# Two residual linear layers with per-sample LoRA adapters, in split float32r

A Trainium2 kernel in raw Bass, and a series of changes to it. Each change is traced through the code, then its result is given.

Each of four 512-token chunks passes through two layers; the tensor engine builds every output tile from three float32r products of high and low halves, plus a stacked low-rank product through bank `pl`. SP loads each numbered item into a raw slot and stores results from `zt`; ScalarE's `high` writes the rounded half, VectorE's `lows` writes the remainder, and `s_hi` and `s_lo` count items in order. VectorE adds the residual, and in layer 1 the bias, to each PSUM tile, and the result is either split for layer 1 or written to `zt`. The lists `sp`, `act` and `dve` are sorted by positions on one scale, on which each phase takes 216 units. Semaphores written by hand order everything: a load waits on `s_lo` for its slot, and a write to `zt` waits on `s_zo` for the earlier store.

## The reference

~~~python
import numpy as np
import jax
import jax.numpy as jnp
def _softmax(x, axis=-1):
    return jax.nn.softmax(x, axis=axis)
def _gelu(x):
    return jax.nn.gelu(x, approximate=True)
def _silu(x):
    return jax.nn.silu(x)
def _sigmoid(x):
    return jax.nn.sigmoid(x)
def _layernorm(x, axis=-1, eps=1e-05):
    m = jnp.mean(x, axis=axis, keepdims=True)
    v = jnp.var(x, axis=axis, keepdims=True)
    return (x - m) / jnp.sqrt(v + eps)
def _scatter_add(tgt, idx, src, axis=0):
    return tgt.at[idx].add(src)
def _segment_sum(src, seg, n):
    return jax.ops.segment_sum(src, seg, n)
kernel_name = 'mk_cond_resid_d2_seqx_r4_ffe75e'
def setup_inputs(seed: int=0):
    np.random.seed(seed)
    _w = jnp.asarray
    def _rec_inputs():
        import jax
        import jax.numpy as jnp
        _rk = jax.random.key(seed)
        x = -0.000125 + 0.9999 * jax.random.normal(jax.random.fold_in(_rk, 1), (8, 256, 1024), jnp.float32)
        _lenS = 256 - jax.random.randint(jax.random.fold_in(_rk, 7), (8,), 0, max(1, 256 // 4) + 1, jnp.int32)
        _lenS2 = 256 - jax.random.randint(jax.random.fold_in(_rk, 8), (8,), 0, max(1, 256 // 4) + 1, jnp.int32)
        itok_B_0_2 = jax.random.randint(jax.random.fold_in(_rk, 11), (8,), 0, 3, jnp.int32)
        itok_B_0_23 = jax.random.randint(jax.random.fold_in(_rk, 12), (8,), 0, 24, jnp.int32)
        return (x, itok_B_0_2, itok_B_0_23)
    x, itok_B_0_2, itok_B_0_23 = _rec_inputs()
    def _L0_cond_setup():
        import jax, jax.numpy as jnp
        import numpy as np
        B, S, D_IN, D_OUT = (4, 512, 1024, 1024)
        R, NUM_LABELERS = (32, 5)
        LORA_SCALING = 16 / 32
        key = jax.random.key(seed)
        k1, k2, k3, k4, k5 = jax.random.split(key, 5)
        x = jax.random.normal(k1, (B, S, D_IN), dtype=jnp.float32)
        labeler_index = jax.random.randint(k2, (B,), 0, NUM_LABELERS, dtype=jnp.int64)
        W = jax.random.normal(k3, (D_OUT, D_IN), dtype=jnp.float32) * 0.02
        lora_A = jax.random.normal(k4, (NUM_LABELERS, D_IN, R), dtype=jnp.float32) * 0.02
        lora_B_w = jax.random.normal(k5, (D_OUT, R), dtype=jnp.float32) * 0.02
        return {'x': x, 'labeler_index': labeler_index, 'W': W, 'lora_A': lora_A, 'lora_B_w': lora_B_w}
    _L0_cond_all = _L0_cond_setup()
    _L0_cond_in = {k: v for k, v in _L0_cond_all.items() if k in ('W', 'lora_A', 'lora_B_w')}
    del _L0_cond_all
    def _L1_cond_setup():
        import jax, jax.numpy as jnp
        import numpy as np
        R = 16
        ALPHA = 32
        SCALING = ALPHA / R
        SLOTS = 32
        IN_F = 1024
        OUT_F = 1024
        B, T = (8, 256)
        key = jax.random.key(seed)
        k1, k2, k3, k4, k5, k6 = jax.random.split(key, 6)
        x = jax.random.normal(k1, (B, T, IN_F), dtype=jnp.float32)
        adapter_mapping = jax.random.randint(k2, (B,), 0, SLOTS, dtype=jnp.int32)
        W = jax.random.normal(k3, (OUT_F, IN_F), dtype=jnp.float32) * 0.02
        b = jax.random.normal(k4, (OUT_F,), dtype=jnp.float32) * 0.02
        lora_As = jax.random.normal(k5, (SLOTS, IN_F, R), dtype=jnp.float32) * 0.02
        lora_Bs = jax.random.normal(k6, (SLOTS, R, OUT_F), dtype=jnp.float32) * 0.02
        return {'x': x, 'adapter_mapping': adapter_mapping, 'W': W, 'b': b, 'lora_As': lora_As, 'lora_Bs': lora_Bs}
    _L1_cond_all = _L1_cond_setup()
    _L1_cond_in = {k: v for k, v in _L1_cond_all.items() if k in ('W', 'b', 'lora_As', 'lora_Bs')}
    del _L1_cond_all
    return {'x': x, 'itok_B_0_2': itok_B_0_2, 'itok_B_0_23': itok_B_0_23, 'L0_cond_W': _L0_cond_in['W'], 'L0_cond_lora_A': _L0_cond_in['lora_A'], 'L0_cond_lora_B_w': _L0_cond_in['lora_B_w'], 'L1_cond_W': _L1_cond_in['W'], 'L1_cond_b': _L1_cond_in['b'], 'L1_cond_lora_As': _L1_cond_in['lora_As'], 'L1_cond_lora_Bs': _L1_cond_in['lora_Bs']}
def reference(x, itok_B_0_2, itok_B_0_23, L0_cond_W, L0_cond_lora_A, L0_cond_lora_B_w, L1_cond_W, L1_cond_b, L1_cond_lora_As, L1_cond_lora_Bs):
    import jax
    import jax.numpy as jnp
    def _L0_cond_ref(x, labeler_index, W, lora_A, lora_B_w):
        import jax, jax.numpy as jnp
        import numpy as np
        B, S, D_IN, D_OUT = (4, 512, 1024, 1024)
        R, NUM_LABELERS = (32, 5)
        LORA_SCALING = 16 / 32
        base = jnp.einsum('bsi,oi->bso', x, W)
        labelers_A = lora_A[labeler_index]
        low = jnp.einsum('bsi,bir->bsr', x, labelers_A)
        delta = jnp.einsum('bsr,or->bso', low, lora_B_w) * LORA_SCALING
        return base + delta
    def _L1_cond_ref(x, adapter_mapping, W, b, lora_As, lora_Bs):
        import jax, jax.numpy as jnp
        import numpy as np
        R = 16
        ALPHA = 32
        SCALING = ALPHA / R
        SLOTS = 32
        IN_F = 1024
        OUT_F = 1024
        B, T = (8, 256)
        base_out = jnp.einsum('bti,oi->bto', x, W) + b
        A = lora_As[adapter_mapping]
        Bm = lora_Bs[adapter_mapping]
        lora_h = jnp.einsum('bti,bir->btr', x, A)
        lora_out = jnp.einsum('btr,bro->bto', lora_h, Bm)
        return base_out + lora_out * SCALING
    x = x + _L0_cond_ref(x, itok_B_0_2, L0_cond_W, L0_cond_lora_A, L0_cond_lora_B_w)
    x = x + _L1_cond_ref(x, itok_B_0_23, L1_cond_W, L1_cond_b, L1_cond_lora_As, L1_cond_lora_Bs)
    return x
_drawn_inputs = setup_inputs
def setup_inputs(seed=0):
    import zlib
    import numpy as np
    out = dict(_drawn_inputs(seed))
    spreads = {}
    factors = {'L1_cond_b': 5.047}
    for name, (base, spread) in spreads.items():
        noise = np.random.default_rng([zlib.crc32(name.encode()), seed]).standard_normal(out[name].shape)
        drawn = base * np.exp(spread * noise) if base else spread * noise
        out[name] = jnp.asarray(drawn.astype(out[name].dtype))
    for name, factor in factors.items():
        out[name] = (out[name] * factor).astype(out[name].dtype)
    return out
~~~

## The kernel

This version passes the check below.

~~~python
from contextlib import ExitStack
import concourse.bass as bass
from concourse import mybir
ACT = mybir.ActivationFunctionType
ALU = mybir.AluOpType
F32 = mybir.dt.float32
F32R = mybir.dt.float32r
NC = 4
T = 512
NK = 8
NO = 8
R = 32
NB = 7
NR = 4
NZ = 2
WARM = 9
SCALE = (16.0 / 32.0, 32.0 / 16.0)
def pe_program():
    prog, pos = [], 0.0
    tile_end, la_end, start = {}, {}, {}
    def put(entry, cost):
        nonlocal pos
        prog.append(entry)
        pos += cost
    for ph in range(2 * NC):
        start[ph] = pos
        first = 4 if ph == 0 else 0
        mains = [(o, k) for k in range(NK) for o in range(first)]
        mains += [(o, k) for o in range(first, NO) for k in range(NK)]
        at_a = NK * max(first, 1) - 1
        waiting, ready = [], None
        for i, (o, k) in enumerate(mains):
            for j in range(3):
                put(("mm", ph, o, k, j), 1)
            if i == at_a:
                for n in range(NK):
                    for j in range(2):
                        put(("la", ph, n, j), 1)
                la_end[ph] = pos
                ready = i + 4
            if k == NK - 1:
                waiting.append(o)
            if ready is not None and i >= ready:
                for x in waiting:
                    put(("lb", ph, x), 1)
                    tile_end[ph * NO + x] = pos
                waiting = []
        assert not waiting
    return prog, tile_end, la_end, start
def bass_two_lora_layers(nc, x, lab0, lab1, w0, a0, b0, w1, bias, a1, b1, out):
    prog, tile_end, la_end, start = pe_program()
    w_d = (w0, w1)
    items = []
    for k in range(NK):
        items += [("x", 0, k), ("w", 0, k, 0)]
        if k == 1:
            items.append(("a", 0))
        if k == 4:
            items += [("b", 0, 0), ("b", 0, 1)]
    items += [("w", 0, k, 1) for k in range(NK)]
    items += [("w", 1, k, h) for h in range(2) for k in range(NK)]
    items = [((0.78 * n - 1.8) / 0.216, it) for n, it in enumerate(items)]
    early = len(items)
    assert items[-1][0] < start[1]
    for c in range(NC):
        s0, s1 = start[2 * c], start[2 * c + 1]
        late = 150 if c == 0 else 90
        items.append((s0 + late, ("a", 2 * c + 1)))
        items += [(s0 + late + 6 + 4 * h, ("b", 2 * c + 1, h)) for h in range(2)]
        if c + 1 < NC:
            items += [(s1 + 20 + 6 * k, ("x", c + 1, k)) for k in range(NK)]
            items.append((s1 + 90, ("a", 2 * c + 2)))
    items.sort(key=lambda e: e[0])
    number = {it: n for n, (_, it) in enumerate(items)}
    slot_of = [n % (NR + NZ) if n < early else n % NR for n in range(len(items))]
    last_in = [max([m for m in range(n) if slot_of[m] == slot_of[n]], default=None) for n in range(len(items))]
    ctx = ExitStack()
    with ctx:
        def sb(name, shape, dt):
            return ctx.enter_context(nc.sbuf_tensor(name, shape, dt))
        def sem(name):
            return ctx.enter_context(nc.semaphore(name))
        wh = [sb(f"wh{l}", [128, NK, 1024], F32R) for l in range(2)]
        wl = [sb(f"wl{l}", [128, NK, 1024], F32R) for l in range(2)]
        vh = [sb(f"vh{l}", [128, NK, T], F32R) for l in range(2)]
        vl = [sb(f"vl{l}", [128, NK, T], F32R) for l in range(2)]
        astk = sb("astk", [128, 2, NK, 4, R], F32R)
        bstk = [sb(f"bstk{l}", [128, 1024], F32R) for l in range(2)]
        pstk = sb("pstk", [128, T], F32R)
        slots = [sb(f"raw{i}", [128, 512], F32) for i in range(NR + NZ)]
        raw = [slots[i] for i in slot_of]
        zt = slots[NR:]
        bias_t = sb("bias_t", [128, NO], F32)
        ps = [ctx.enter_context(nc.psum_tensor(f"ps{i}", [128, 512], F32)) for i in range(8)]
        pl = ps[7]
        s_raw = [sem(f"s_raw{i}") for i in range(NR + NZ)]
        s_con = sem("s_con")
        s_hi = sem("s_hi")
        s_lo = sem("s_lo")
        s_mm = sem("s_mm")
        s_la = sem("s_la")
        s_ph = sem("s_ph")
        s_w0 = sem("s_w0")
        s_w1 = sem("s_w1")
        s_az = sem("s_az")
        s_pl = sem("s_pl")
        s_t = sem("s_t")
        s_y = sem("s_y")
        s_yh = sem("s_yh")
        s_ev = sem("s_ev")
        s_zo = [sem(f"s_zo{i}") for i in range(NZ)]
        def dmas(it):
            return {"x": 1, "w": 1, "a": 2}.get(it[0]) or (4 if it[1] % 2 == 0 else 8)
        landed, total = [], [0] * (NR + NZ)
        for n, (_, it) in enumerate(items):
            total[slot_of[n]] += 16 * dmas(it)
            landed.append(total[slot_of[n]])
        def wait_raw(eng, n):
            eng.wait_ge(s_raw[slot_of[n]], landed[n])
        def raw_a(n, l):
            r = R if l == 0 else R // 2
            return raw[n][:, 0:2 * NK * r].rearrange("p (b k r) -> p b k r", b=2, k=NK)
        def tile_of(ph, o):
            return ph * NO + o
        sp, act, dve = [], [], []
        def load(n, it):
            def emit(eng):
                if last_in[n] is not None:
                    eng.wait_ge(s_lo, last_in[n] + 1)
                slot, done = raw[n], s_raw[slot_of[n]]
                if it[0] == "x":
                    eng.dma_start(slot[:, :], x[it[1], it[2]]).then_inc(done, 16)
                elif it[0] == "w":
                    eng.dma_start(slot[:, :], w_d[it[1]][it[2], it[3]]).then_inc(done, 16)
                elif it[0] == "a":
                    c, l = divmod(it[1], 2)
                    labels, table, top = ((lab0, a0, 4), (lab1, a1, 31))[l]
                    dst = raw_a(n, l)
                    for b in range(2):
                        v = eng.value_load(labels[:, 2 * c + b:2 * c + b + 1], min_val=0, max_val=top)
                        src = table[bass.ds(v, 1)].rearrange("s p f -> (s p) f")
                        eng.dma_start(dst[:, b].rearrange("p k r -> p (k r)"), src).then_inc(done, 16)
                else:
                    c, l = divmod(it[1], 2)
                    h = it[2]
                    if l == 0:
                        for q in range(4):
                            eng.dma_start(slot[q * R:(q + 1) * R, :], b0[h]).then_inc(done, 16)
                        return
                    for b in range(2):
                        v = eng.value_load(lab1[:, 2 * c + b:2 * c + b + 1], min_val=0, max_val=31)
                        src = b1[bass.ds(v, 1), h].rearrange("s r f -> (s r) f")
                        for q in range(4):
                            p = q * R + b * R // 2
                            eng.dma_start(slot[p:p + R // 2, :], src).then_inc(done, 16)
            return emit
        def parts(n, it):
            if it[0] == "x":
                return raw[n][:, :], vh[0][:, it[2], :], vl[0][:, it[2], :], 1.0
            if it[0] == "w":
                o = slice(512 * it[3], 512 * (it[3] + 1))
                return raw[n][:, :], wh[it[1]][:, it[2], o], wl[it[1]][:, it[2], o], 1.0
            l = it[1] % 2
            o = slice(512 * it[2], 512 * (it[2] + 1))
            return raw[n][:, :], bstk[l][:, o], bstk[l][:, o], SCALE[l]
        def a_groups(n, l):
            if l == 0:
                return [(raw_a(n, l).rearrange("p b k r -> p (b k) r"),
                         astk[:, :, :, :, :].rearrange("p b k q r -> p (b k) q r"))]
            r = R // 2
            return [(raw_a(n, l)[:, b], astk[:, b, :, :, b * r:(b + 1) * r]) for b in range(2)]
        def high(n, it):
            def emit(eng):
                wait_raw(eng, n)
                if it[0] == "x" and it[1] > 0:
                    eng.wait_ge(s_ev, tile_of(2 * it[1] - 1, 0))
                if it[0] == "b" and it[1] > 1:
                    eng.wait_ge(s_mm, tile_of(it[1] - 1, 0))
                if it[0] != "a":
                    src, hi, _, scale = parts(n, it)
                    eng.activation(hi, src, ACT.Copy, scale=scale).then_inc(s_hi, 1)
                    return
                if it[1] > 0:
                    eng.wait_ge(s_la, it[1])
                else:
                    eng.wait_ge(s_w1, 1)
                if it[1] % 2:
                    eng.wait_ge(s_az, it[1] // 2 + 1)
                for src, dst in a_groups(n, it[1] % 2):
                    m, r = src.shape[1], src.shape[2]
                    ins = eng.activation(dst[:, :, 0:3, :], src.unsqueeze(2).to_broadcast([128, m, 3, r]), ACT.Copy)
                ins.then_inc(s_hi, 1)
            return emit
        def lows(n, it):
            def emit(eng):
                eng.wait_ge(s_hi, n + 1)
                if it[0] == "a":
                    for src, dst in a_groups(n, it[1] % 2):
                        ins = eng.tensor_tensor(dst[:, :, 3, :], src, dst[:, :, 0, :].bitcast(F32), ALU.subtract)
                    ins.then_inc(s_lo, 1)
                    return
                src, hi, lo, scale = parts(n, it)
                if it[0] != "b":
                    eng.tensor_tensor(lo, src, hi.bitcast(F32), ALU.subtract).then_inc(s_lo, 1)
                    return
                rows = slice(2 * R, 3 * R)
                eng.scalar_tensor_tensor(out=lo[rows], in0=src[rows], scalar=scale, in1=hi[rows].bitcast(F32),
                                         op0=ALU.mult, op1=ALU.subtract).then_inc(s_lo, 1)
            return emit
        for n, (p, it) in enumerate(items):
            sp.append((p - 40, load(n, it)))
            act.append((p, high(n, it)))
            dve.append((p + 1.5, lows(n, it)))
        def high_p(ph):
            def emit(eng):
                eng.wait_ge(s_la, ph + 1)
                eng.activation(pstk[:, :], pl[:, :], ACT.Copy).then_inc(s_ph, 1)
            return emit
        def low_p(ph):
            def emit(eng):
                eng.wait_ge(s_ph, ph + 1)
                eng.tensor_tensor(pstk[R:2 * R, :], pl[R:2 * R, :], pstk[R:2 * R, :].bitcast(F32),
                                  ALU.subtract).then_inc(s_pl, 1)
            return emit
        for ph in range(2 * NC):
            act.append((la_end[ph] + 0.5, high_p(ph)))
            dve.append((la_end[ph] + 3.5, low_p(ph)))
        def first_add(g):
            ph, o = divmod(g, NO)
            l = ph % 2
            def emit(eng):
                eng.wait_ge(s_mm, g + 1)
                bank = ps[g % NB]
                if l == 0:
                    eng.tensor_tensor(bank[:, :], bank[:, :], vl[0][:, o, :].bitcast(F32),
                                      ALU.add).then_inc(s_t, 1)
                else:
                    if g == NO:
                        eng.wait_ge(s_con, 16)
                    eng.scalar_tensor_tensor(out=bank[:, :], in0=bank[:, :], scalar=bias_t[:, o:o + 1],
                                             in1=vl[1][:, o, :].bitcast(F32), op0=ALU.add,
                                             op1=ALU.add).then_inc(s_t, 1)
            return emit
        def blocks0(g):
            return (g // (2 * NO)) * NO + g % NO
        def second_add(g):
            ph, o = divmod(g, NO)
            n = blocks0(g)
            def emit(eng):
                eng.wait_ge(s_t, g + 1)
                bank = ps[g % NB]
                if ph % 2 == 0:
                    eng.tensor_tensor(bank[:, :], bank[:, :], vh[0][:, o, :].bitcast(F32),
                                      ALU.add).then_inc(s_y, 1)
                else:
                    if n >= NZ:
                        eng.wait_ge(s_zo[n % NZ], 16 * (n // NZ))
                    eng.tensor_tensor(zt[n % NZ][:, :], bank[:, :], vh[1][:, o, :].bitcast(F32),
                                      ALU.add).then_inc(s_ev, 1)
            return emit
        def high_y(g):
            o = g % NO
            def emit(eng):
                eng.wait_ge(s_y, blocks0(g) + 1)
                eng.activation(vh[1][:, o, :], ps[g % NB][:, :], ACT.Copy).then_inc(s_yh, 1)
            return emit
        def low_y(g):
            o = g % NO
            def emit(eng):
                eng.wait_ge(s_yh, blocks0(g) + 1)
                eng.tensor_tensor(vl[1][:, o, :], ps[g % NB][:, :], vh[1][:, o, :].bitcast(F32),
                                  ALU.subtract).then_inc(s_ev, 1)
            return emit
        def store(g):
            n = blocks0(g)
            def emit(eng):
                eng.wait_ge(s_ev, g + 1)
                eng.dma_start(out[g // (2 * NO), g % NO], zt[n % NZ][:, :]).then_inc(s_zo[n % NZ], 16)
            return emit
        free_at = 0.0
        for g in range(2 * NC * NO):
            e = max(tile_end[g], free_at)
            free_at = e + 8
            dve.append((e + 0.5, first_add(g)))
            dve.append((e + 3.5, second_add(g)))
            if (g // NO) % 2 == 0:
                act.append((e + 6.0, high_y(g)))
                dve.append((e + 8.4, low_y(g)))
            else:
                sp.append((e + 7.0, store(g)))
        for queue in (sp, act, dve):
            queue.sort(key=lambda e: e[0])
        with nc.Block() as block:
            @block.sync
            def _(eng):
                for n, (_, emit) in enumerate(sp):
                    if n == 3:
                        eng.dma_start(bias_t[:, :], bias).then_inc(s_con, 16)
                    emit(eng)
                for i in range(NZ):
                    eng.wait_ge(s_zo[i], 16 * (NC * NO // NZ))
            @block.scalar
            def _(eng):
                for _, emit in act:
                    emit(eng)
            @block.vector
            def _(eng):
                eng.memset(astk[:, 0, 0:4].rearrange("p k q r -> p (k q r)").bitcast(F32), 0.0).then_inc(s_w0, 1)
                for _, emit in dve:
                    emit(eng)
            @block.gpsimd
            def _(eng):
                for c in range(NC):
                    eng.wait_ge(s_la, 2 * c + 1)
                    for b in range(2):
                        r = R // 2
                        ins = eng.memset(astk[:, b, :, :, (1 - b) * r:(2 - b) * r].bitcast(F32), 0.0)
                    ins.then_inc(s_az, 1)
            @block.tensor
            def _(eng):
                eng.wait_ge(s_w0, 1)
                for i in range(WARM):
                    ins = eng.matmul(pl[:, :], astk[:, 0, 0].rearrange("p q r -> p (q r)"),
                                     astk[:, 0, 0:4].rearrange("p k q r -> p (k q r)"), start=True, stop=True)
                ins.then_inc(s_w1, 1)
                for entry in prog:
                    kind, ph = entry[0], entry[1]
                    c, l = divmod(ph, 2)
                    if kind == "mm":
                        _, _, o, k, j = entry
                        g = tile_of(ph, o)
                        wn = number["w", l, k, o // 4]
                        if j == 0:
                            if k == 0 and g >= NB:
                                eng.wait_ge(s_ev, g - NB + 1)
                            if c == 0:
                                eng.wait_ge(s_hi, wn + 1)
                            if l == 0:
                                eng.wait_ge(s_hi, number["x", c, k] + 1)
                            else:
                                eng.wait_ge(s_ev, tile_of(ph - 1, k) + 1)
                        elif j == 1 and l == 0:
                            eng.wait_ge(s_lo, number["x", c, k] + 1)
                        elif j == 2 and c == 0:
                            eng.wait_ge(s_lo, wn + 1)
                        w = (wl if j == 2 else wh)[l][:, k, 128 * o:128 * (o + 1)]
                        v = (vl if j == 1 else vh)[l][:, k, :]
                        eng.matmul(ps[g % NB][:, :], w, v, start=(k == 0 and j == 0), stop=False)
                    elif kind == "la":
                        _, _, k, j = entry
                        if k == 0 and j == 0:
                            eng.wait_ge(s_lo, number["a", ph] + 1)
                            if ph:
                                eng.wait_ge(s_pl, ph)
                        for b in range(2):
                            cols = slice(b * T // 2, (b + 1) * T // 2)
                            ins = eng.matmul(pl[:, cols], astk[:, b, k].rearrange("p q r -> p (q r)"),
                                             (vl if j else vh)[l][:, k, cols], start=(k == 0 and j == 0 and b == 0),
                                             stop=(k == NK - 1 and j == 1), skip_group_check=True)
                        if k == NK - 1 and j == 1:
                            ins.then_inc(s_la, 1)
                    else:
                        o = entry[2]
                        eng.wait_ge(s_pl, ph + 1)
                        if l == 1 or c == 0:
                            eng.wait_ge(s_lo, number["b", ph, o // 4] + 1)
                        eng.matmul(ps[tile_of(ph, o) % NB][:, :], bstk[l][:, 128 * o:128 * (o + 1)], pstk[:, :],
                                   start=False, stop=True).then_inc(s_mm, 1)
def kernel(x, itok_B_0_2, itok_B_0_23, L0_cond_W, L0_cond_lora_A, L0_cond_lora_B_w,
           L1_cond_W, L1_cond_b, L1_cond_lora_As, L1_cond_lora_Bs):
    import numpy as np
    import concourse.bacc as bacc
    from concourse.bass_utils import run_bass_kernel_spmd
    def weights(w):
        w = np.asarray(w).reshape(2, 512, NK, 128)
        return np.ascontiguousarray(w.transpose(2, 0, 3, 1))
    def down(a, r):
        a = np.asarray(a)
        n = a.shape[0]
        return np.ascontiguousarray(a.reshape(n, NK, 128, r).transpose(0, 2, 1, 3)).reshape(n, 128, NK * r)
    xs = np.asarray(x).reshape(NC, T, NK, 128)
    lora_b0 = np.asarray(L0_cond_lora_B_w).reshape(2, 512, 32)
    lora_b1 = np.asarray(L1_cond_lora_Bs).reshape(32, 16, 2, 512)
    arrays = {
        "x": np.ascontiguousarray(xs.transpose(0, 2, 3, 1)),
        "lab0": np.ascontiguousarray(itok_B_0_2).reshape(1, 8),
        "lab1": np.ascontiguousarray(itok_B_0_23).reshape(1, 8),
        "w0": weights(L0_cond_W),
        "a0": down(L0_cond_lora_A, 32),
        "b0": np.ascontiguousarray(lora_b0.transpose(0, 2, 1)),
        "w1": weights(L1_cond_W),
        "bias": np.ascontiguousarray(np.asarray(L1_cond_b).reshape(NO, 128).T),
        "a1": down(L1_cond_lora_As, 16),
        "b1": np.ascontiguousarray(lora_b1.transpose(0, 2, 1, 3)),
    }
    nc = bacc.Bacc("TRN2", target_bir_lowering=False, num_devices=1, dynamic_dma_scratch_size=1024)
    args = {n: nc.dram_tensor(f"in_{n}", a.shape, mybir.dt.from_np(a.dtype), kind="ExternalInput").ap()
            for n, a in arrays.items()}
    out = nc.dram_tensor("out_z", (NC, NO, 128, T), F32, kind="ExternalOutput").ap()
    bass_two_lora_layers(nc, **args, out=out)
    r = run_bass_kernel_spmd(nc, [{f"in_{n}": a for n, a in arrays.items()}], core_ids=[0])
    z = np.asarray(r.results[0]["out_z"])
    return np.ascontiguousarray(z.transpose(0, 3, 1, 2)).reshape(8, 256, 1024)
~~~

## The check

Each version is built for the chip and then run in the instruction-level simulator with its race detector on. The run must end, and the outputs must be finite and agree with the reference within bounds. A version can fail by a data race (a PSUM bank conflict among them), a semaphore race, a deadlock, NaN or inf, wrong values, a read of memory that it has not written, or a refusal by the build. The simulator fills memory that was never written with NaN and refuses most reads of bytes that still belong to an earlier tile.

## Change 1, to the kernel above

~~~diff
--- before.py
+++ after.py
@@ -95,6 +95,7 @@
         pl = ps[7]
         s_raw = [sem(f"s_raw{i}") for i in range(NR + NZ)]
         s_con = sem("s_con")
+        s_lab = sem("s_lab")
         s_hi = sem("s_hi")
         s_lo = sem("s_lo")
         s_mm = sem("s_mm")
@@ -110,7 +111,7 @@
         s_ev = sem("s_ev")
         s_zo = [sem(f"s_zo{i}") for i in range(NZ)]
         def dmas(it):
-            return {"x": 1, "w": 1, "a": 2}.get(it[0]) or (4 if it[1] % 2 == 0 else 8)
+            return {"x": 1, "w": 1, "a": 2}.get(it[0]) or (1 if it[1] % 2 == 0 else 8)
         landed, total = [], [0] * (NR + NZ)
         for n, (_, it) in enumerate(items):
             total[slot_of[n]] += 16 * dmas(it)
~~~

The change lowers the DMA count that `dmas` returns for layer-0 `b` items from four to one and creates a semaphore `s_lab`. Two things are to be checked: whether `landed[n]` equals the sum of the increments that `load` has put on `s_raw` by the end of item n, and whether the kernel's waits and increments remain complete with `s_lab` declared.

For a layer-0 `b` item, `load` runs `for q in range(4):` and ends each `eng.dma_start(slot[q * R:(q + 1) * R, :], b0[h])` with `.then_inc(done, 16)`, so the item adds 64. `("b", 0, 0)` is item 11 and uses slot 11 % 6 = 5, after item 5, which added 16. The slot's true total is 80, while `landed[11]` is now 16 + 16 = 32.

`high` for item 11 calls `wait_raw`, a wait for 32 on the sixth member of `s_raw`. SP waits once on `s_lo` and then issues the four DMAs with no wait between them. The Trainium skill's page "DMA: Bandwidth & Descriptors" says such transfers complete without FIFO order, so any of them can supply the 16 that reaches 32, and the other row groups can still be in flight. Item 12 in slot 0 has the same fault, 48 against 96, but stands later in `act`.

`s_lab = sem("s_lab")` only creates a semaphore, and nothing waits on it. The wait of item 11 is a semaphore race.

Verdict: it fails with a semaphore race.

Result: the version failed with a semaphore race.

~~~text
SemaphoreRace: Activation (I-925) waits for semaphore $105 s_raw5 >= 32, which can be met by SP (I-103) (incremented it to 32) and also by SP (I-106) (incremented it to 80): on hardware the wait may pass after either.
~~~

## Change 2, to the kernel above

~~~diff
--- before.py
+++ after.py
@@ -13,7 +13,6 @@
 NB = 7
 NR = 4
 NZ = 2
-WARM = 9
 SCALE = (16.0 / 32.0, 32.0 / 16.0)
 def pe_program():
     prog, pos = [], 0.0
@@ -59,8 +58,7 @@
             items += [("b", 0, 0), ("b", 0, 1)]
     items += [("w", 0, k, 1) for k in range(NK)]
     items += [("w", 1, k, h) for h in range(2) for k in range(NK)]
-    items = [((0.78 * n - 1.8) / 0.216, it) for n, it in enumerate(items)]
-    early = len(items)
+    items = [(3.5 * (n - 2), it) for n, it in enumerate(items)]
     assert items[-1][0] < start[1]
     for c in range(NC):
         s0, s1 = start[2 * c], start[2 * c + 1]
@@ -72,8 +70,6 @@
             items.append((s1 + 90, ("a", 2 * c + 2)))
     items.sort(key=lambda e: e[0])
     number = {it: n for n, (_, it) in enumerate(items)}
-    slot_of = [n % (NR + NZ) if n < early else n % NR for n in range(len(items))]
-    last_in = [max([m for m in range(n) if slot_of[m] == slot_of[n]], default=None) for n in range(len(items))]
     ctx = ExitStack()
     with ctx:
         def sb(name, shape, dt):
@@ -87,21 +83,18 @@
         astk = sb("astk", [128, 2, NK, 4, R], F32R)
         bstk = [sb(f"bstk{l}", [128, 1024], F32R) for l in range(2)]
         pstk = sb("pstk", [128, T], F32R)
-        slots = [sb(f"raw{i}", [128, 512], F32) for i in range(NR + NZ)]
-        raw = [slots[i] for i in slot_of]
-        zt = slots[NR:]
+        raw = [sb(f"raw{i}", [128, 512], F32) for i in range(NR)]
+        zt = [sb(f"zt{i}", [128, T], F32) for i in range(NZ)]
         bias_t = sb("bias_t", [128, NO], F32)
         ps = [ctx.enter_context(nc.psum_tensor(f"ps{i}", [128, 512], F32)) for i in range(8)]
         pl = ps[7]
-        s_raw = [sem(f"s_raw{i}") for i in range(NR + NZ)]
+        s_raw = [sem(f"s_raw{i}") for i in range(NR)]
         s_con = sem("s_con")
         s_hi = sem("s_hi")
         s_lo = sem("s_lo")
         s_mm = sem("s_mm")
         s_la = sem("s_la")
         s_ph = sem("s_ph")
-        s_w0 = sem("s_w0")
-        s_w1 = sem("s_w1")
         s_az = sem("s_az")
         s_pl = sem("s_pl")
         s_t = sem("s_t")
@@ -111,23 +104,23 @@
         s_zo = [sem(f"s_zo{i}") for i in range(NZ)]
         def dmas(it):
             return {"x": 1, "w": 1, "a": 2}.get(it[0]) or (4 if it[1] % 2 == 0 else 8)
-        landed, total = [], [0] * (NR + NZ)
+        landed, total = [], [0] * NR
         for n, (_, it) in enumerate(items):
-            total[slot_of[n]] += 16 * dmas(it)
-            landed.append(total[slot_of[n]])
+            total[n % NR] += 16 * dmas(it)
+            landed.append(total[n % NR])
         def wait_raw(eng, n):
-            eng.wait_ge(s_raw[slot_of[n]], landed[n])
+            eng.wait_ge(s_raw[n % NR], landed[n])
         def raw_a(n, l):
             r = R if l == 0 else R // 2
-            return raw[n][:, 0:2 * NK * r].rearrange("p (b k r) -> p b k r", b=2, k=NK)
+            return raw[n % NR][:, 0:2 * NK * r].rearrange("p (b k r) -> p b k r", b=2, k=NK)
         def tile_of(ph, o):
             return ph * NO + o
         sp, act, dve = [], [], []
         def load(n, it):
             def emit(eng):
-                if last_in[n] is not None:
-                    eng.wait_ge(s_lo, last_in[n] + 1)
-                slot, done = raw[n], s_raw[slot_of[n]]
+                if n >= NR:
+                    eng.wait_ge(s_lo, n - NR + 1)
+                slot, done = raw[n % NR], s_raw[n % NR]
                 if it[0] == "x":
                     eng.dma_start(slot[:, :], x[it[1], it[2]]).then_inc(done, 16)
                 elif it[0] == "w":
@@ -156,13 +149,13 @@
             return emit
         def parts(n, it):
             if it[0] == "x":
-                return raw[n][:, :], vh[0][:, it[2], :], vl[0][:, it[2], :], 1.0
+                return raw[n % NR][:, :], vh[0][:, it[2], :], vl[0][:, it[2], :], 1.0
             if it[0] == "w":
                 o = slice(512 * it[3], 512 * (it[3] + 1))
-                return raw[n][:, :], wh[it[1]][:, it[2], o], wl[it[1]][:, it[2], o], 1.0
+                return raw[n % NR][:, :], wh[it[1]][:, it[2], o], wl[it[1]][:, it[2], o], 1.0
             l = it[1] % 2
             o = slice(512 * it[2], 512 * (it[2] + 1))
-            return raw[n][:, :], bstk[l][:, o], bstk[l][:, o], SCALE[l]
+            return raw[n % NR][:, :], bstk[l][:, o], bstk[l][:, o], SCALE[l]
         def a_groups(n, l):
             if l == 0:
                 return [(raw_a(n, l).rearrange("p b k r -> p (b k) r"),
@@ -182,8 +175,6 @@
                     return
                 if it[1] > 0:
                     eng.wait_ge(s_la, it[1])
-                else:
-                    eng.wait_ge(s_w1, 1)
                 if it[1] % 2:
                     eng.wait_ge(s_az, it[1] // 2 + 1)
                 for src, dst in a_groups(n, it[1] % 2):
@@ -305,7 +296,6 @@
                     emit(eng)
             @block.vector
             def _(eng):
-                eng.memset(astk[:, 0, 0:4].rearrange("p k q r -> p (k q r)").bitcast(F32), 0.0).then_inc(s_w0, 1)
                 for _, emit in dve:
                     emit(eng)
             @block.gpsimd
@@ -314,15 +304,10 @@
                     eng.wait_ge(s_la, 2 * c + 1)
                     for b in range(2):
                         r = R // 2
-                        ins = eng.memset(astk[:, b, :, :, (1 - b) * r:(2 - b) * r].bitcast(F32), 0.0)
+                        ins = eng.memset(astk[:, b, :, :, (1 - b) * r:(2 - b) * r], 0.0)
                     ins.then_inc(s_az, 1)
             @block.tensor
             def _(eng):
-                eng.wait_ge(s_w0, 1)
-                for i in range(WARM):
-                    ins = eng.matmul(pl[:, :], astk[:, 0, 0].rearrange("p q r -> p (q r)"),
-                                     astk[:, 0, 0:4].rearrange("p k q r -> p (k q r)"), start=True, stop=True)
-                ins.then_inc(s_w1, 1)
                 for entry in prog:
                     kind, ph = entry[0], entry[1]
                     c, l = divmod(ph, 2)
~~~

The change drops the warm-up matmuls, gives `zt` its own buffers, rotates `raw` over `NR` slots, respaces the early items, and lets the GpSimd memset address `astk` without `bitcast(F32)`. Two things are to be checked: whether each load into `raw[n % NR]` waits for the last reader of that slot, and whether the build accepts the memset of `astk` at its declared type.

`load` runs `eng.wait_ge(s_lo, n - NR + 1)` for every n from 4 on. `lows` increments `s_lo` once per item, in item order on one engine, and itself waits for `s_hi` at n + 1, so it comes after ScalarE's read of the same buffer. A count of n - 3 therefore includes item n - 4, the previous user of `raw[n % NR]`. `total[n % NR]` and `wait_raw` use the same index, and `zt` no longer shares these buffers. The first place holds.

`astk` is declared as `sb("astk", [128, 2, NK, 4, R], F32R)`. The GpSimd line now passes `astk[:, b, :, :, (1 - b) * r:(2 - b) * r]` directly, and a slice keeps the declared type, so the output operand of the memset is float32r. A memset cannot write float32r, and both memsets of the kernel above take a float32 bitcast of `astk` for that reason. The constant is harmless, since 0.0 is all zero bits in either type; the operand's type alone is illegal.

The first trip, c = 0 and b = 0, already forms this instruction, so the build refuses the kernel before anything executes.

Verdict: the build refuses it.

Result: the version was refused by the build.

~~~text
AssertionError: memset: ap has dtype dt.float32r, which MEMSET cannot write (the compiler back end fails NEFF generation with NCC_IXCG864, an ISA check); memset a float32 bitcast of the access pattern instead, ap.bitcast(dt.float32), which fills it with the constant's float32 bits (a float32r matmul truncates the low 12 mantissa bits of whatever the tile holds)
  line 385, in kernel: bass_two_lora_layers(nc, **args, out=out)
  line 301, in bass_two_lora_layers: @block.gpsimd
  line 307, in _: ins = eng.memset(astk[:, b, :, :, (1 - b) * r:(2 - b) * r], 0.0)
~~~

## Change 3, to the kernel above

~~~diff
--- before.py
+++ after.py
@@ -47,16 +47,14 @@
                 waiting = []
         assert not waiting
     return prog, tile_end, la_end, start
-def bass_two_lora_layers(nc, x, lab0, lab1, w0, a0, b0, w1, bias, a1, b1, out):
+def bass_two_lora_layers(nc, x, labels, w0, a0, b0, w1, bias, a1, b1, out):
     prog, tile_end, la_end, start = pe_program()
     w_d = (w0, w1)
     items = []
     for k in range(NK):
         items += [("x", 0, k), ("w", 0, k, 0)]
-        if k == 1:
-            items.append(("a", 0))
-        if k == 4:
-            items += [("b", 0, 0), ("b", 0, 1)]
+    items.insert(5, ("a", 0))
+    items += [("b", 0, 0), ("b", 0, 1)]
     items += [("w", 0, k, 1) for k in range(NK)]
     items += [("w", 1, k, h) for h in range(2) for k in range(NK)]
     items = [((0.78 * n - 1.8) / 0.216, it) for n, it in enumerate(items)]
@@ -64,9 +62,8 @@
     assert items[-1][0] < start[1]
     for c in range(NC):
         s0, s1 = start[2 * c], start[2 * c + 1]
-        late = 150 if c == 0 else 90
-        items.append((s0 + late, ("a", 2 * c + 1)))
-        items += [(s0 + late + 6 + 4 * h, ("b", 2 * c + 1, h)) for h in range(2)]
+        items.append((s1 - 60, ("a", 2 * c + 1)))
+        items += [(s1 + 12 + 4 * h, ("b", 2 * c + 1, h)) for h in range(2)]
         if c + 1 < NC:
             items += [(s1 + 20 + 6 * k, ("x", c + 1, k)) for k in range(NK)]
             items.append((s1 + 90, ("a", 2 * c + 2)))
@@ -91,10 +88,12 @@
         raw = [slots[i] for i in slot_of]
         zt = slots[NR:]
         bias_t = sb("bias_t", [128, NO], F32)
+        label_t = sb("label_t", [1, 16], mybir.dt.int32)
         ps = [ctx.enter_context(nc.psum_tensor(f"ps{i}", [128, 512], F32)) for i in range(8)]
         pl = ps[7]
         s_raw = [sem(f"s_raw{i}") for i in range(NR + NZ)]
         s_con = sem("s_con")
+        s_lab = sem("s_lab")
         s_hi = sem("s_hi")
         s_lo = sem("s_lo")
         s_mm = sem("s_mm")
@@ -110,7 +109,7 @@
         s_ev = sem("s_ev")
         s_zo = [sem(f"s_zo{i}") for i in range(NZ)]
         def dmas(it):
-            return {"x": 1, "w": 1, "a": 2}.get(it[0]) or (4 if it[1] % 2 == 0 else 8)
+            return {"x": 1, "w": 1, "a": 2}.get(it[0]) or (1 if it[1] % 2 == 0 else 8)
         landed, total = [], [0] * (NR + NZ)
         for n, (_, it) in enumerate(items):
             total[slot_of[n]] += 16 * dmas(it)
@@ -123,6 +122,17 @@
         def tile_of(ph, o):
             return ph * NO + o
         sp, act, dve = [], [], []
+        label = {}
+        def read_labels(ph):
+            def emit(eng):
+                if ph == 0:
+                    eng.wait_ge(s_lab, 16)
+                c, l = divmod(ph, 2)
+                top = (4, 31)[l]
+                for b in range(2):
+                    i = 8 * l + 2 * c + b
+                    label[ph, b] = eng.value_load(label_t[:, i:i + 1], min_val=0, max_val=top)
+            return emit
         def load(n, it):
             def emit(eng):
                 if last_in[n] is not None:
@@ -133,23 +143,16 @@
                 elif it[0] == "w":
                     eng.dma_start(slot[:, :], w_d[it[1]][it[2], it[3]]).then_inc(done, 16)
                 elif it[0] == "a":
-                    c, l = divmod(it[1], 2)
-                    labels, table, top = ((lab0, a0, 4), (lab1, a1, 31))[l]
+                    l = it[1] % 2
                     dst = raw_a(n, l)
                     for b in range(2):
-                        v = eng.value_load(labels[:, 2 * c + b:2 * c + b + 1], min_val=0, max_val=top)
-                        src = table[bass.ds(v, 1)].rearrange("s p f -> (s p) f")
+                        src = (a0, a1)[l][bass.ds(label[it[1], b], 1)].rearrange("s p f -> (s p) f")
                         eng.dma_start(dst[:, b].rearrange("p k r -> p (k r)"), src).then_inc(done, 16)
+                elif it[1] % 2 == 0:
+                    eng.dma_start(slot[:, :], b0[it[2]].unsqueeze(0).to_broadcast([4, R, 512])).then_inc(done, 16)
                 else:
-                    c, l = divmod(it[1], 2)
-                    h = it[2]
-                    if l == 0:
-                        for q in range(4):
-                            eng.dma_start(slot[q * R:(q + 1) * R, :], b0[h]).then_inc(done, 16)
-                        return
                     for b in range(2):
-                        v = eng.value_load(lab1[:, 2 * c + b:2 * c + b + 1], min_val=0, max_val=31)
-                        src = b1[bass.ds(v, 1), h].rearrange("s r f -> (s r) f")
+                        src = b1[bass.ds(label[it[1], b], 1), it[2]].rearrange("s r f -> (s r) f")
                         for q in range(4):
                             p = q * R + b * R // 2
                             eng.dma_start(slot[p:p + R // 2, :], src).then_inc(done, 16)
@@ -208,7 +211,9 @@
                                          op0=ALU.mult, op1=ALU.subtract).then_inc(s_lo, 1)
             return emit
         for n, (p, it) in enumerate(items):
-            sp.append((p - 40, load(n, it)))
+            if it[0] == "a":
+                sp.append((p - 80.1, read_labels(it[1])))
+            sp.append((p - 80, load(n, it)))
             act.append((p, high(n, it)))
             dve.append((p + 1.5, lows(n, it)))
         def high_p(ph):
@@ -294,7 +299,9 @@
             @block.sync
             def _(eng):
                 for n, (_, emit) in enumerate(sp):
-                    if n == 3:
+                    if n == 2:
+                        eng.dma_start(label_t[:, :], labels).then_inc(s_lab, 16)
+                    if n == 12:
                         eng.dma_start(bias_t[:, :], bias).then_inc(s_con, 16)
                     emit(eng)
                 for i in range(NZ):
@@ -383,8 +390,7 @@
     lora_b1 = np.asarray(L1_cond_lora_Bs).reshape(32, 16, 2, 512)
     arrays = {
         "x": np.ascontiguousarray(xs.transpose(0, 2, 3, 1)),
-        "lab0": np.ascontiguousarray(itok_B_0_2).reshape(1, 8),
-        "lab1": np.ascontiguousarray(itok_B_0_23).reshape(1, 8),
+        "labels": np.concatenate([np.asarray(itok_B_0_2), np.asarray(itok_B_0_23)]).reshape(1, 16),
         "w0": weights(L0_cond_W),
         "a0": down(L0_cond_lora_A, 32),
         "b0": np.ascontiguousarray(lora_b0.transpose(0, 2, 1)),
~~~

The change loads the labels into `label_t` once, fills the layer-0 `b` slot with one broadcast DMA, reorders and retimes several items, and queues loads at `p - 80`. Two things are to be checked: whether the broadcast from `b0` fills all four row groups of `slot`, and whether no load waiting on `s_lo` in `sp` holds back a store that its own release needs.

`b0[it[2]].unsqueeze(0).to_broadcast([4, R, 512])` yields 4 × 32 × 512 = 65,536 elements, as many as `slot[:, :]` with 128 × 512. In row order, row r of copy q falls on partition 32q + r, so all four row groups are filled. A repeating source is allowed, as the Trainium skill's page "DMA: Bandwidth & Descriptors" states. One DMA adds 16, and `dmas` returns 1, so `landed` for items 17 and 18 is exact, 64 in each slot. The label DMA goes out at entry 2 of `sp`, and `read_labels(0)` waits for it at entry 5.

The first store, tile 8, is queued at 269 + 7 = 276. The last load ahead of it is `("a", 2)`, item 54, at 306 - 80 = 226. It waits for `s_lo` at 51, which `lows` of item 50 supplies at 260 + 1.5 = 261.5 in `dve`. The first `second_add` that waits on a store is tile 10's, at 310.5, so VectorE reaches 261.5 without any store. The following chunks repeat this 432 units later: load at 658, release at 693.5, store at 708. No circle forms.

Verdict: it passes the check.

Result: the version passed the check.

## Change 4, to the kernel above

~~~diff
--- before.py
+++ after.py
@@ -62,14 +62,14 @@
     items = [((0.78 * n - 1.8) / 0.216, it) for n, it in enumerate(items)]
     early = len(items)
     assert items[-1][0] < start[1]
+    items += [(start[1] + 20 + 5 * k, ("w", 1, k, 1)) for k in range(NK)]
     for c in range(NC):
         s0, s1 = start[2 * c], start[2 * c + 1]
-        late = 150 if c == 0 else 90
-        items.append((s0 + late, ("a", 2 * c + 1)))
-        items += [(s0 + late + 6 + 4 * h, ("b", 2 * c + 1, h)) for h in range(2)]
+        items.append((s1 - 60, ("a", 2 * c + 1)))
+        items += [(s1 + 12 + 4 * h, ("b", 2 * c + 1, h)) for h in range(2)]
         if c + 1 < NC:
-            items += [(s1 + 20 + 6 * k, ("x", c + 1, k)) for k in range(NK)]
-            items.append((s1 + 90, ("a", 2 * c + 2)))
+            items += [(s1 + 70 + 6 * k, ("x", c + 1, k)) for k in range(NK)]
+            items.append((s1 + 130, ("a", 2 * c + 2)))
     items.sort(key=lambda e: e[0])
     number = {it: n for n, (_, it) in enumerate(items)}
     slot_of = [n % (NR + NZ) if n < early else n % NR for n in range(len(items))]
~~~

The change adds eight `("w", 1, k, 1)` items timed after `start[1]` and moves the layer-1 `a` and `b` items and the later `x` and `a` items. Two things are to be checked: whether every phase-1 matmul on the upper halves of `wh[1]` and `wl[1]` is ordered against each write there, and whether the retimed `sp`, `act` and `dve` queues always advance.

`("w", 1, k, 1)` now stands in `items` twice, as n = 35 + k and as n = 46 + k, both filling the upper halves with the same data. The comprehension for `number` keeps the later n. In phase 1, tiles with o of 4 or more wait for `s_hi` at 46 + k + 1 when j is 0 and for `s_lo` at the same count when j is 2. Both counters rise in item order, so both writes precede the reads. The second `high` cannot overtake the first `lows`: load 46 waits for `s_lo` at 39, past item 35, and loads 47 to 53 wait for 44 or more.

Loads are queued at p - 40 and the first store, tile 8, at 276. `("x", 1, 5)`, item 59, is also at 276 and sorts first; it needs `lows` of item 55, at 293.5. Item 61 at 288, ahead of the store at 289, needs item 57's, at 305.5. The first `second_add` that waits on a store is at 310.5, so both releases come earlier. `("a", 2)` at 306 needs 311.5, but the store of tile 8 is already ahead of it. Chunks 1 and 2 repeat these gaps 432 units later, and the queues advance.

Verdict: it passes the check.

Result: the version passed the check.

## Change 5, on top of change 4

~~~diff
--- before.py
+++ after.py
@@ -95,6 +95,7 @@
         pl = ps[7]
         s_raw = [sem(f"s_raw{i}") for i in range(NR + NZ)]
         s_con = sem("s_con")
+        s_lab = sem("s_lab")
         s_hi = sem("s_hi")
         s_lo = sem("s_lo")
         s_mm = sem("s_mm")
@@ -110,7 +111,7 @@
         s_ev = sem("s_ev")
         s_zo = [sem(f"s_zo{i}") for i in range(NZ)]
         def dmas(it):
-            return {"x": 1, "w": 1, "a": 2}.get(it[0]) or (4 if it[1] % 2 == 0 else 8)
+            return {"x": 1, "w": 1, "a": 2}.get(it[0]) or (1 if it[1] % 2 == 0 else 8)
         landed, total = [], [0] * (NR + NZ)
         for n, (_, it) in enumerate(items):
             total[slot_of[n]] += 16 * dmas(it)
~~~

The change makes `dmas` return one instead of four for layer-0 `b` items and declares a semaphore `s_lab`. Two things are to be checked: whether the eight `("w", 1, k, 1)` items after `start[1]` still wait for their own data through `wait_raw`, and whether `high` on a layer-0 `b` item starts only after every DMA that `load` issued for it has landed.

The added items are n = 46 + k in slots n % 4. Slot 0 receives n = 48 and 52, and it earlier held item 12, `("b", 0, 1)`, for which `load` still issues four DMAs while `dmas` counts one. From item 12 on, `landed` in that slot is 48 short: `landed[48]` is 272, yet the increments through item 44 already reach 304. So k = 2 and k = 6 do not wait for their own data, while the other six, in slots 1 to 3, do.

A fault of the same origin stands earlier in `act`. `("b", 0, 0)` is item 11 in slot 5, after item 5 with 16. Its four `eng.dma_start(slot[q * R:(q + 1) * R, :], b0[h])` each add 16 and bring the count to 80, but `landed[11]` is 32. SP places no wait between the four, so any one of them can lift the count to 32 while the rest are in flight.

`high` of item 11 is queued near position 31 and that of item 48 at 246, so item 11 is met first. Its wait can pass on part of its data, which is a semaphore race.

Verdict: it fails with a semaphore race.

Result: the version failed with a semaphore race.

~~~text
SemaphoreRace: Activation (I-941) waits for semaphore $105 s_raw5 >= 32, which can be met by SP (I-103) (incremented it to 32) and also by SP (I-106) (incremented it to 80): on hardware the wait may pass after either.
~~~

## Change 6, to the kernel above

~~~diff
--- before.py
+++ after.py
@@ -13,7 +13,6 @@
 NB = 7
 NR = 4
 NZ = 2
-WARM = 9
 SCALE = (16.0 / 32.0, 32.0 / 16.0)
 def pe_program():
     prog, pos = [], 0.0
@@ -72,8 +71,6 @@
             items.append((s1 + 90, ("a", 2 * c + 2)))
     items.sort(key=lambda e: e[0])
     number = {it: n for n, (_, it) in enumerate(items)}
-    slot_of = [n % (NR + NZ) if n < early else n % NR for n in range(len(items))]
-    last_in = [max([m for m in range(n) if slot_of[m] == slot_of[n]], default=None) for n in range(len(items))]
     ctx = ExitStack()
     with ctx:
         def sb(name, shape, dt):
@@ -87,21 +84,18 @@
         astk = sb("astk", [128, 2, NK, 4, R], F32R)
         bstk = [sb(f"bstk{l}", [128, 1024], F32R) for l in range(2)]
         pstk = sb("pstk", [128, T], F32R)
-        slots = [sb(f"raw{i}", [128, 512], F32) for i in range(NR + NZ)]
-        raw = [slots[i] for i in slot_of]
-        zt = slots[NR:]
+        raw = [sb(f"raw{i}", [128, 512], F32) for i in range(NR)]
+        zt = [sb(f"zt{i}", [128, T], F32) for i in range(NZ)]
         bias_t = sb("bias_t", [128, NO], F32)
         ps = [ctx.enter_context(nc.psum_tensor(f"ps{i}", [128, 512], F32)) for i in range(8)]
         pl = ps[7]
-        s_raw = [sem(f"s_raw{i}") for i in range(NR + NZ)]
+        s_raw = [sem(f"s_raw{i}") for i in range(NR)]
         s_con = sem("s_con")
         s_hi = sem("s_hi")
         s_lo = sem("s_lo")
         s_mm = sem("s_mm")
         s_la = sem("s_la")
         s_ph = sem("s_ph")
-        s_w0 = sem("s_w0")
-        s_w1 = sem("s_w1")
         s_az = sem("s_az")
         s_pl = sem("s_pl")
         s_t = sem("s_t")
@@ -111,23 +105,23 @@
         s_zo = [sem(f"s_zo{i}") for i in range(NZ)]
         def dmas(it):
             return {"x": 1, "w": 1, "a": 2}.get(it[0]) or (4 if it[1] % 2 == 0 else 8)
-        landed, total = [], [0] * (NR + NZ)
+        landed, total = [], [0] * NR
         for n, (_, it) in enumerate(items):
-            total[slot_of[n]] += 16 * dmas(it)
-            landed.append(total[slot_of[n]])
+            total[n % NR] += 16 * dmas(it)
+            landed.append(total[n % NR])
         def wait_raw(eng, n):
-            eng.wait_ge(s_raw[slot_of[n]], landed[n])
+            eng.wait_ge(s_raw[n % NR], landed[n])
         def raw_a(n, l):
             r = R if l == 0 else R // 2
-            return raw[n][:, 0:2 * NK * r].rearrange("p (b k r) -> p b k r", b=2, k=NK)
+            return raw[n % NR][:, 0:2 * NK * r].rearrange("p (b k r) -> p b k r", b=2, k=NK)
         def tile_of(ph, o):
             return ph * NO + o
         sp, act, dve = [], [], []
         def load(n, it):
             def emit(eng):
-                if last_in[n] is not None:
-                    eng.wait_ge(s_lo, last_in[n] + 1)
-                slot, done = raw[n], s_raw[slot_of[n]]
+                if n >= NR:
+                    eng.wait_ge(s_lo, n - NR + 1)
+                slot, done = raw[n % NR], s_raw[n % NR]
                 if it[0] == "x":
                     eng.dma_start(slot[:, :], x[it[1], it[2]]).then_inc(done, 16)
                 elif it[0] == "w":
@@ -156,13 +150,13 @@
             return emit
         def parts(n, it):
             if it[0] == "x":
-                return raw[n][:, :], vh[0][:, it[2], :], vl[0][:, it[2], :], 1.0
+                return raw[n % NR][:, :], vh[0][:, it[2], :], vl[0][:, it[2], :], 1.0
             if it[0] == "w":
                 o = slice(512 * it[3], 512 * (it[3] + 1))
-                return raw[n][:, :], wh[it[1]][:, it[2], o], wl[it[1]][:, it[2], o], 1.0
+                return raw[n % NR][:, :], wh[it[1]][:, it[2], o], wl[it[1]][:, it[2], o], 1.0
             l = it[1] % 2
             o = slice(512 * it[2], 512 * (it[2] + 1))
-            return raw[n][:, :], bstk[l][:, o], bstk[l][:, o], SCALE[l]
+            return raw[n % NR][:, :], bstk[l][:, o], bstk[l][:, o], SCALE[l]
         def a_groups(n, l):
             if l == 0:
                 return [(raw_a(n, l).rearrange("p b k r -> p (b k) r"),
@@ -182,8 +176,6 @@
                     return
                 if it[1] > 0:
                     eng.wait_ge(s_la, it[1])
-                else:
-                    eng.wait_ge(s_w1, 1)
                 if it[1] % 2:
                     eng.wait_ge(s_az, it[1] // 2 + 1)
                 for src, dst in a_groups(n, it[1] % 2):
@@ -305,7 +297,6 @@
                     emit(eng)
             @block.vector
             def _(eng):
-                eng.memset(astk[:, 0, 0:4].rearrange("p k q r -> p (k q r)").bitcast(F32), 0.0).then_inc(s_w0, 1)
                 for _, emit in dve:
                     emit(eng)
             @block.gpsimd
@@ -318,11 +309,6 @@
                     ins.then_inc(s_az, 1)
             @block.tensor
             def _(eng):
-                eng.wait_ge(s_w0, 1)
-                for i in range(WARM):
-                    ins = eng.matmul(pl[:, :], astk[:, 0, 0].rearrange("p q r -> p (q r)"),
-                                     astk[:, 0, 0:4].rearrange("p k q r -> p (k q r)"), start=True, stop=True)
-                ins.then_inc(s_w1, 1)
                 for entry in prog:
                     kind, ph = entry[0], entry[1]
                     c, l = divmod(ph, 2)
~~~

The change removes the warm-up matmuls with `s_w0` and `s_w1`, gives `zt` separate buffers, and rotates all loads over `NR` slots of `raw`. Two things are to be checked: whether every load, wait and reader of item n agrees on `raw[n % NR]` and `s_raw[n % NR]`, and whether the first writes of `astk` and `pl` need no ordering that `s_w1` supplied.

`load` for item n fills `raw[n % NR]` and increments `s_raw[n % NR]`; `wait_raw`, `parts` and `raw_a` use the same index, and `landed` sums over `total[n % NR]`. Reuse waits for `s_lo` at n - 3, which includes `lows` of item n - 4, itself behind that item's `high` through `s_hi`. `zt` has separate buffers, so its first two writes meet no raw data. The last load before the first store at 276 is `("a", 2)` at 266, and its release, `lows` of item 50, is at 261.5.

`s_w1` held `high` of `("a", 0)` back until the warm-up matmuls had read `astk`, and those matmuls are gone. That `high` writes planes 0 to 2 of all of `astk`, `lows` writes plane 3, and the first `la` matmul waits for `s_lo` at 5. In `pl` that matmul has `start` set for k = 0, j = 0, b = 0. By the Trainium skill's page "PSUM — Partial Sum Buffer" this clears the bits of the whole bank, so the b = 1 half overwrites too. `high_p` reads only after `s_la`. Both places hold.

Verdict: it passes the check.

Result: the version passed the check.

## Change 7, on top of change 6

~~~diff
--- before.py
+++ after.py
@@ -58,8 +58,7 @@
             items += [("b", 0, 0), ("b", 0, 1)]
     items += [("w", 0, k, 1) for k in range(NK)]
     items += [("w", 1, k, h) for h in range(2) for k in range(NK)]
-    items = [((0.78 * n - 1.8) / 0.216, it) for n, it in enumerate(items)]
-    early = len(items)
+    items = [(3.5 * (n - 2), it) for n, it in enumerate(items)]
     assert items[-1][0] < start[1]
     for c in range(NC):
         s0, s1 = start[2 * c], start[2 * c + 1]
@@ -89,7 +88,7 @@
         bias_t = sb("bias_t", [128, NO], F32)
         ps = [ctx.enter_context(nc.psum_tensor(f"ps{i}", [128, 512], F32)) for i in range(8)]
         pl = ps[7]
-        s_raw = [sem(f"s_raw{i}") for i in range(NR)]
+        s_raw = [sem(f"s_raw{i}") for i in range(NR + NZ)]
         s_con = sem("s_con")
         s_hi = sem("s_hi")
         s_lo = sem("s_lo")
~~~

The change respaces the early items to `3.5 * (n - 2)`, removes the variable `early`, and declares `NR + NZ` semaphores in `s_raw`. Two things are to be checked: whether the new positions leave `sp`, `act` and `dve` in an order in which every wait is eventually met, and whether the waits and increments of each item still use the same member of `s_raw`.

Early item n now sits at 3.5 × (n - 2), so item 42 is at 140, below `("a", 1)` at 150, and the numbering stays. Tile 0 is first added at 125.5 in `dve`. By then the PE program has used items up to 22, whose `lows` is at 71.5; all of phase 0 needs items up to 26, at 85.5. `high_p(0)` at 112.5 in `act` needs items up to 18, at 56. The layer-1 weights end at 141.5, ahead of tile 8's add at 269.5. The last load before the first store at 276 is `("a", 2)` at 266, released by `lows` of item 50 at 261.5, while the first wait on a store is at 310.5. A load's wait can point to a later position, but SP holds no store before 276; every wait in `act` and `dve` looks back to an earlier position.

`s_raw` has six members, but `load` and `wait_raw` both index `n % NR`, at most 3, and `total` has `NR` entries. The item order is the same, so `landed` is too, and members 4 and 5 take part in no wait. `early` had no reader left in the version it starts from, where slots come from `n % NR`. Both places hold.

Verdict: it passes the check.

Result: the version passed the check.

## Change 8, on top of change 3

~~~diff
--- before.py
+++ after.py
@@ -56,17 +56,18 @@
     items.insert(5, ("a", 0))
     items += [("b", 0, 0), ("b", 0, 1)]
     items += [("w", 0, k, 1) for k in range(NK)]
-    items += [("w", 1, k, h) for h in range(2) for k in range(NK)]
+    items += [("w", 1, k, 0) for k in range(NK)]
     items = [((0.78 * n - 1.8) / 0.216, it) for n, it in enumerate(items)]
     early = len(items)
     assert items[-1][0] < start[1]
+    items += [(start[1] + 20 + 5 * k, ("w", 1, k, 1)) for k in range(NK)]
     for c in range(NC):
         s0, s1 = start[2 * c], start[2 * c + 1]
         items.append((s1 - 60, ("a", 2 * c + 1)))
         items += [(s1 + 12 + 4 * h, ("b", 2 * c + 1, h)) for h in range(2)]
         if c + 1 < NC:
-            items += [(s1 + 20 + 6 * k, ("x", c + 1, k)) for k in range(NK)]
-            items.append((s1 + 90, ("a", 2 * c + 2)))
+            items += [(s1 + 70 + 6 * k, ("x", c + 1, k)) for k in range(NK)]
+            items.append((s1 + 130, ("a", 2 * c + 2)))
     items.sort(key=lambda e: e[0])
     number = {it: n for n, (_, it) in enumerate(items)}
     slot_of = [n % (NR + NZ) if n < early else n % NR for n in range(len(items))]
~~~

The change moves the `("w", 1, k, 1)` loads to positions after `start[1]` and delays the next chunk's `x` and `a` items. Two things are to be checked: whether the phase-1 matmuls wait for the upper halves of `wh[1]` and `wl[1]`, and whether loads queued at `p - 80` in `sp` never hold back a store on which `second_add` and then `lows` depend.

With 35 early items, `("a", 1)` is item 35, the layer-1 `b` items are 36 and 37, and `("w", 1, k, 1)` is n = 38 + k. In phase 1 the matmuls with o of 4 or more wait for `s_hi` and `s_lo` at n + 1, since c is 0. The upper halves are ordered.

The `x` items of chunk 1 are 46 to 53 at 286 + 6k, and `("a", 2)` is item 54 at 346. Its load is queued in `sp` at 346 - 80 = 266, ahead of the first store, tile 8, at 276. Item 54 shares slot 2 with item 50, so it waits for `s_lo` at 51. `lows` of item 50 is at 310 + 1.5 = 311.5 in `dve`. One unit ahead, at 307 + 3.5 = 310.5, stands `second_add` of tile 10, whose block number is 2, and it waits for 16 on `s_zo[0]`.

That 16 comes from the store of tile 8. VectorE stands at 310.5 with `s_lo` at 50; SP stands at the load of item 54 and never reaches the store. The circle is closed, and the kernel deadlocks.

Verdict: it deadlocks.

Result: the version deadlocked.

~~~text
DeadlockException: Deadlock detected!
simulate(): machine quiescent with 39 timeline(s) still parked — deadlock:
  core 0 I-1044: parked on SemWait { wait: SyncWait { sync_type: semaphore, id: 121, ant_name: Some("s_zo0"), wait_mode: sem_ge_imm, wait_value: Some(16), wait_reg: None }, receive_overhead_ns: 7 }
  core 0 I-1046: parked on DeviceAcquire { device: Engine { engine: DVE, component: WAIT_STAGE }, role: OTHER, parts: DeviceParts { mask: 65535, mode: 0 } }
  core 0 I-1048: parked on DeviceAcquire { device: Engine { engine: DVE, component: WAIT_STAGE }, role: OTHER, parts: DeviceParts { mask: 65535, mode: 0 } }
  core 0 I-1050: parked on DeviceAcquire { device: Engine { engine: DVE, component: WAIT_STAGE }, role: OTHER, parts: DeviceParts { mask: 65535, mode: 0 } }
[cut]
~~~

## Change 9, on top of change 3

~~~diff
--- before.py
+++ after.py
@@ -56,10 +56,11 @@
     items.insert(5, ("a", 0))
     items += [("b", 0, 0), ("b", 0, 1)]
     items += [("w", 0, k, 1) for k in range(NK)]
-    items += [("w", 1, k, h) for h in range(2) for k in range(NK)]
+    items += [("w", 1, k, 0) for k in range(NK)]
     items = [((0.78 * n - 1.8) / 0.216, it) for n, it in enumerate(items)]
     early = len(items)
     assert items[-1][0] < start[1]
+    items += [(start[1] + 20 + 5 * k, ("w", 1, k, 1)) for k in range(NK)]
     for c in range(NC):
         s0, s1 = start[2 * c], start[2 * c + 1]
         items.append((s1 - 60, ("a", 2 * c + 1)))
@@ -211,9 +212,11 @@
                                          op0=ALU.mult, op1=ALU.subtract).then_inc(s_lo, 1)
             return emit
         for n, (p, it) in enumerate(items):
+            free = -1e3 if last_in[n] is None else items[last_in[n]][0] + 2
+            asked = max(p - 80, free)
             if it[0] == "a":
-                sp.append((p - 80.1, read_labels(it[1])))
-            sp.append((p - 80, load(n, it)))
+                sp.append((asked - 0.1, read_labels(it[1])))
+            sp.append((asked, load(n, it)))
             act.append((p, high(n, it)))
             dve.append((p + 1.5, lows(n, it)))
         def high_p(ph):
~~~

The change moves the `("w", 1, k, 1)` loads after `start[1]` and queues each load no earlier than two units past the position of its slot's previous item. Two things are to be checked: whether `read_labels` is emitted before every load that uses its `label` entries, and whether the new order of `sp` lets loads and stores proceed without waiting on each other in a cycle.

For an `a` item, `read_labels` is queued at `asked - 0.1` and its load at `asked`, so SP fills `label` first. Item 5 has no predecessor in its slot, so `read_labels(0)` stays behind the label DMA issued at entry 2. The layer-1 `b` loads reuse the entries of `("a", 2 * c + 1)`: in chunk 0 they are at 148 and 152, after that item's 112.8.

`asked` is at least two units past the position of `last_in[n]`, and that item's `lows` stands at 1.5 past it. A load therefore waits only on an earlier entry of `dve`. `asked` also stays below p: item 42, for instance, asks at 238 and is read from 246 on. A store at e + 7 waits on its `second_add` at e + 3.5, and a `second_add` waits on the store two tiles back, whose e is at least 38 lower.

In numbers, `("a", 2)`, item 54, is queued at 268 and needs `lows` of item 50, at 267.5. The first store is at 276, and the first wait on a store at 310.5. Every one of these waits looks back on the common scale, so loads and stores form no cycle.

Verdict: it passes the check.

Result: the version passed the check.

## Change 10, to the kernel above

~~~diff
--- before.py
+++ after.py
@@ -156,13 +156,13 @@
             return emit
         def parts(n, it):
             if it[0] == "x":
-                return raw[n][:, :], vh[0][:, it[2], :], vl[0][:, it[2], :], 1.0
+                return raw[n % NR][:, :], vh[0][:, it[2], :], vl[0][:, it[2], :], 1.0
             if it[0] == "w":
                 o = slice(512 * it[3], 512 * (it[3] + 1))
-                return raw[n][:, :], wh[it[1]][:, it[2], o], wl[it[1]][:, it[2], o], 1.0
+                return raw[n % NR][:, :], wh[it[1]][:, it[2], o], wl[it[1]][:, it[2], o], 1.0
             l = it[1] % 2
             o = slice(512 * it[2], 512 * (it[2] + 1))
-            return raw[n][:, :], bstk[l][:, o], bstk[l][:, o], SCALE[l]
+            return raw[n % NR][:, :], bstk[l][:, o], bstk[l][:, o], SCALE[l]
         def a_groups(n, l):
             if l == 0:
                 return [(raw_a(n, l).rearrange("p b k r -> p (b k) r"),
~~~

The change makes `parts` take its source as `raw[n % NR]` instead of `raw[n]` for `x`, `w` and `b` items. Two things are to be checked: whether `raw[n % NR]` is the buffer that `load` filled for item n, and whether the `wait_raw` and `s_lo` waits protect that buffer while `high` and `lows` read it.

`raw` has one entry per item, `raw = [slots[i] for i in slot_of]`, and early items use slot n % 6. `raw[n % NR]` is therefore one of `raw[0]` to `raw[3]`, which are slots 0 to 3. For items 0 to 3 the two indices agree, and item 4 is an `a` item, which takes `raw_a`. Item 5, `("x", 0, 2)`, is filled by `load` into slot 5, but `parts` now returns `raw[5 % 4]`, which is slot 1.

`high` of item 5 waits for 16 on slot 5's semaphore, the right count for data that it no longer reads. Slot 1 first held item 1, and item 7, `("x", 0, 3)`, is loaded there next. That load waits only for `s_lo` at 2, the `lows` of item 1, so nothing orders it against ScalarE's read for item 5.

The read overlaps a DMA write to the same buffer under a wait on another semaphore, which is a data race. The values are wrong as well, because slot 1 holds a weight block or another `x` block; the race detector meets the unordered access at this first wrong read, before any output is compared.

Verdict: it fails with a data race.

Result: the version failed with a data race.

~~~text
RaceCondition: Single-core race (core 0)
READ(raw1) without proper synchronization with prior op WRITE(raw1) that updates s_raw1 to 32, but this READ only waited on s_raw1 >= 16. The prior op is SDMA packets on HWDGE queue of SP (qSPDynamicHW) engines 0,1,2,3,4,5,6,7,8,9,10,11,12,13,14,15 (#9 on engine 0).
Prior Instruction I-95 :  SP DMACopy wait:S[s_lo]>=2 out=[dt.float32@raw1_set:[[512, 128], [1, 512]]] in=[dt.float32@in_x_set+196608:[[512, 128], [1, 512]]] queue=qSPDynamicHW mode=Copy oob_is_err=True cce_op=AluOpType.bypass single_packet=False ant_dge_precooked=True  update:S[s_raw1]+=16
Current Instruction I-913 : ACT Activation wait:S[s_raw5]>=16 out=[dt.float32r@vh0_set+1024:[[4096, 128], [1, 512]]] in=[dt.float32@raw1_set:[[512, 128], [1, 512]], 0, 1, 0] func=ActivationFunctionType.Copy  update:S[s_hi]++1
~~~
